# A change to a kernel

A Trainium2 kernel in raw Bass. Each change is traced through the code before it is run; then its result is given, and at the end why.

## The inputs

From the reference program:

~~~python
kernel_name = 'mk_gnn_ffn_d4_gnn_r16_22e692'
~~~

The reference program's inputs, by name, type and shape:

~~~text
x: float32 [3125, 256]
src: int32 [50000]
dst: int32 [50000]
edge_attr_256: float32 [50000, 256]
L0_gnn_W: float32 [256, 8, 32]
L0_gnn_att_src: float32 [8, 32]
L0_gnn_att_dst: float32 [8, 32]
L0_gnn_bias: float32 [256]
L0_ffn_gate_w: float32 [256, 16]
L0_ffn_gate_b: float32 [16]
L0_ffn_w1: float32 [16, 256, 512]
L0_ffn_b1: float32 [16, 512]
L0_ffn_w2: float32 [16, 512, 256]
L0_ffn_b2: float32 [16, 256]
L0_ffn_gamma: float32 [256]
L0_ffn_beta: float32 [256]
L1_gnn_W: float32 [8, 256, 32]
L1_gnn_a_src: float32 [8, 32]
L1_gnn_a_dst: float32 [8, 32]
L1_ffn_Wr: float32 [256, 8]
L1_ffn_br: float32 [8]
L1_ffn_W1: float32 [8, 256, 512]
L1_ffn_b1: float32 [8, 512]
L1_ffn_W2: float32 [8, 512, 256]
L1_ffn_b2: float32 [8, 256]
L1_ffn_gamma: float32 [256]
L1_ffn_beta: float32 [256]
L2_gnn_W1: float32 [256, 8, 32]
L2_gnn_a_src1: float32 [8, 32]
L2_gnn_a_dst1: float32 [8, 32]
L2_gnn_b1: float32 [256]
L2_gnn_W2: float32 [256, 1, 256]
L2_gnn_a_src2: float32 [1, 256]
L2_gnn_a_dst2: float32 [1, 256]
L2_gnn_b2: float32 [256]
L2_ffn_W_gat: float32 [256, 16]
L2_ffn_att_src: float32 [4, 4]
L2_ffn_att_dst: float32 [4, 4]
L2_ffn_b_gat: float32 [16]
L2_ffn_ln_gamma: float32 [16]
L2_ffn_ln_beta: float32 [16]
L2_ffn_W1: float32 [4, 256, 512]
L2_ffn_b1: float32 [4, 512]
L2_ffn_W2: float32 [4, 512, 256]
L2_ffn_b2: float32 [4, 256]
L2_ffn_edge_index: int32 [2, 65536]
L3_gnn_Wq: float32 [256, 256]
L3_gnn_bq: float32 [256]
L3_gnn_Wk: float32 [256, 256]
L3_gnn_bk: float32 [256]
L3_gnn_Wv: float32 [256, 256]
L3_gnn_bv: float32 [256]
L3_gnn_We: float32 [256, 256]
L3_gnn_Ws: float32 [256, 256]
L3_gnn_bs: float32 [256]
L3_ffn_Wr: float32 [256, 8]
L3_ffn_br: float32 [8]
L3_ffn_W1: float32 [8, 256, 256]
L3_ffn_b1: float32 [8, 256]
L3_ffn_g1: float32 [8, 256]
L3_ffn_be1: float32 [8, 256]
L3_ffn_m1: float32 [8, 256]
L3_ffn_v1: float32 [8, 256]
L3_ffn_W2: float32 [8, 256, 256]
L3_ffn_b2: float32 [8, 256]
L3_ffn_g2: float32 [8, 256]
L3_ffn_be2: float32 [8, 256]
L3_ffn_m2: float32 [8, 256]
L3_ffn_v2: float32 [8, 256]
L3_ffn_Wo: float32 [8, 256, 256]
L3_ffn_bo: float32 [8, 256]
~~~

## The kernel

This version passes the check below. Parts that the changes do not touch are left out, as marked.

~~~python
import math
from contextlib import ExitStack
import numpy as np
import concourse.bass as bass
from concourse import mybir
F32 = mybir.dt.float32
BF16 = mybir.dt.bfloat16
I32 = mybir.dt.int32
U32 = mybir.dt.uint32
ALU = mybir.AluOpType
ACT = mybir.ActivationFunctionType
AX = mybir.AxisListType
P = 128
N_NODES = 3125
D = 256
DC = D // P
NT = -(-N_NODES // P)
NPAD = NT * P
LAST = N_NODES - (NT - 1) * P
N_EDGES = 50000
HEADS = 8
C = D // HEADS
ROW = D + HEADS
STEPS = (N_EDGES + NT * (P - 1)) // P + 1
BATCH = 8
SLOTS = 4
KK = P // HEADS
# ... lines 28 to 33 stand in the diff
NEG = -1.0e30
UN = 5
assert NT % UN == 0
CK = 16
# ... lines 38 to 41 left out
PIECES = 3
MOE_T = (2 * NPAD + MOE_E * (P - 1)) // P
HC = C + 1
HW = HEADS * HC
RW = HW + HEADS
assert STEPS % (2 * CK) == 0 and CK * HEADS == P and CK == 4 * GR
class Phase:
    def __init__(self, nc, name):
        self.nc, self.name, self.stack = nc, name, ExitStack()
# ... lines 51 to 55 left out
    def sb(self, name, shape, dt=F32):
        return self.stack.enter_context(self.nc.sbuf_tensor(f"{self.name}_{name}", shape, dt))
    def psum(self, name, shape, dt=F32):
        return self.stack.enter_context(self.nc.psum_tensor(f"{self.name}_{name}", shape, dt))
    def sem(self, name):
        return self.stack.enter_context(self.nc.semaphore(f"{self.name}_{name}"))
class Chain:
    def __init__(self, eng, sem):
        self.eng, self.sem, self.n = eng, sem, 0
# ... lines 65 to 110 left out
            def _(sp):
                full = (NT - 1) * P
                sp.dma_start(K.x[:, 0:NT - 1, :], x_in[0:full, :].rearrange("(t p) d -> p t d", p=P)).then_inc(x_in_sem, 16)
                sp.wait_ge(x_zero, 1)
                sp.dma_start(K.x[0:LAST, NT - 1, :], x_in[full:N_NODES, :]).then_inc(x_in_sem, 16)
                sp.wait_ge(x_in_sem, 32)
def edge_schedule(nc, K, src, dst, unused_rows):
    G4 = 4
    KP = STEPS // G4
    NCH, CH = 125, N_EDGES // 125
    SHIFTS = 7
    with Phase(nc, "sched") as ph:
        pad_d = [nc.dram_tensor(f"{s}_pad", (EPAD // P, P), I32, kind="Internal").ap() for s in ("src", "dst")]
# ... lines 124 to 159 left out
        rows = ph.sb("rows", [KP, G4, 2, P])
# ... lines 161 to 169 left out
        last = ph.sb("last", [KP, G4, P])
# ... lines 171 to 175 left out
        pads, ld, made, dv, offs, rdy = (ph.sem(s) for s in ("pads", "ld", "made", "dv", "offs", "rdy"))
# ... lines 177 to 180 left out
        with nc.Block() as block:
# ... lines 182 to 234 left out
            def _(act):
                act.wait_ge(zeros_set, 1)
                for n in range(16):
                    act.dma_start(unused_rows.rearrange("r d -> (r d)").rearrange("(n p q) -> n p q", n=16, p=P)[n], zeros[:]).then_inc(zeroed, 16)
                act.wait_ge(zeroed, 256)
# ... lines 240 to 336 left out
            def _(pe):
# ... lines 338 to 340 left out
                for n, frm in enumerate((rel, bad, None, idc, last)):
# ... lines 342 to 345 left out
                    for g in range(G4):
                        rows_of = rows[:, g, 0, :] if frm is None else frm[:, g, :]
                        turned = nc.tensor.transpose(ps_tab[:, g * KP:(g + 1) * KP], rows_of, K.ident[0:KP, 0:KP])
                    turned.then_inc(tab_done, 1)
def norm_stats(nc, dve, ch, y, ph, stats_done, var_ready, std_ready, eps, stat, mean, rstd, a, b):
    with dve.Fori(0, NT // UN) as i:
        for u in range(UN):
            nc.vector.bn_stats(stat[:, bass.ds(i * UN + u, 1), :].rearrange("p a s -> p (a s)"),
# ... lines 354 to 360 stand in the diff
    ch.link(nc.vector.scalar_tensor_tensor(rstd[:], b[:], 0.25, b[:], ALU.mult, ALU.mult))
# ... lines 362 to 368 stand in the diff
    ch.link(nc.vector.tensor_scalar(b[:], b[:], -0.5, 1.5, ALU.mult, ALU.add))
    ch.link(nc.vector.tensor_tensor(rstd[:], b[:], rstd[:], ALU.mult))
def norm_and_transpose(nc, K, name, y, xn, xnT, norm=True):
    with Phase(nc, name) as ph:
        stat = ph.sb("stat", [P, NT, 6])
        mean, rstd, a, b = (ph.sb(s, [P, NT]) for s in ("mean", "rstd", "a", "b"))
        ps = [ph.psum(f"ps{u}", [P, DC, P]) for u in range(UN)]
        stats_done, var_ready, std_ready, dv, xn_ready, turned, kept = (
            ph.sem(s) for s in ("stats_done", "var_ready", "std_ready", "dv", "xn_ready", "turned", "kept"))
        with nc.Block() as block:
# ... lines 379 to 391 left out
            def _(pe):
                for t in range(NT):
# ... lines 394 to 399 left out
                    last.then_inc(turned, 1)
            @block.scalar
            def _(act):
                if norm:
                    act.wait_ge(var_ready, 1)
                    nc.scalar.activation(b[:], a[:], ACT.Sqrt).then_inc(std_ready, 1)
                with act.Fori(0, NT // UN) as i:
# ... lines 407 to 412 stand in the diff
            return stack.enter_context(nc.sbuf_tensor(name, shape, dt))
        self.x = sb("x", [P, NT, D])
        self.ident = sb("ident", [P, P])
        self.ones = sb("ones", [P, P])
        self.col = sb("col", [P, P])
        self.row = sb("row", [P, 1])
# ... lines 419 to 433 left out
        self.of_tile = sb("of_tile", [P, CK])
        self.of_head = sb("of_head", [P, HEADS])
# ... lines 436 to 442 stand in the diff
        prod = ph.sb("prod", [P, 2, DC, D])
# ... lines 444 to 449 stand in the diff
        with nc.Block() as block:
            @block.gpsimd
            def _(pool):
                nc.gpsimd.memset(h[:, :, 0:HW].rearrange("p t (h c) -> p t h c", c=HC)[:, :, :, C], 1.0).then_inc(ones_set, 1)
            @block.sync
            def _(sp):
# ... lines 456 to 464 left out
                with sp.Fori(0, NT // UN) as i:
                    sp.wait_ge(h_kept, i * UN + UN)
                    sp.dma_start(h_rows[bass.ds(i * UN * P, UN * P), :].rearrange("(t p) d -> p t d", p=P),
                                 h[:, bass.ds(i * UN, UN), 0:RW]).then_inc(stored, 16)
                sp.wait_ge(stored, 16 * (NT // UN))
# ... lines 470 to 476 stand in the diff
                        ch.note(nc.vector.tensor_tensor(prod[:, a, c, :], w[:, c, 0:D], a_b[:, a, :], ALU.mult))
# ... lines 478 to 481 left out
                for a in range(2):
# ... lines 483 to 488 stand in the diff
                for j in range(PIECES):
                    piece = adp[:, 0:NT, j, :]
# ... lines 491 to 494 left out
                if own is not None:
                    ch.link(nc.vector.tensor_tensor(own[:], h[:, :, HW:RW], near, ALU.add))
# ... lines 497 to 504 stand in the diff
                        last = nc.tensor.matmul(ps[t % UN][:], xnT[:, c, t * P:(t + 1) * P], w[:, c, :], start=(c == 0), stop=(c == DC - 1))
# ... lines 506 to 517 stand in the diff
    MW = HW + (HEADS if loops else 0)
    NG4 = CK // GR
# ... lines 520 to 522 left out
    with Phase(nc, name) as ph:
# ... lines 524 to 529 left out
        lg = ph.sb("lg", [P, 2, CK, HEADS])
# ... lines 531 to 535 left out
        top = ph.sb("top", [HEADS, 2, 2 * CK])
# ... lines 537 to 570 left out
            def _(sp):
                for c in range(NCK):
                    if c >= 2:
                        sp.wait_ge(hotT_built, c - 1)
                    sp.dma_start(rel_b[:, c % 2, :], over_partitions(K.rel_rows[c * CK:(c + 1) * CK, :].rearrange("s e -> (s e)"))).then_inc(rel_in[c % 2], 16)
# ... lines 576 to 814 left out
    _, ids = nc.values_load_multi_w_load_instructions(K.blk_row[0:1, bass.ds(c * CK, CK)], engines=(engine,), min_val=0, max_val=NT,
                                                            skip_runtime_bounds_check_because="edge_schedule counts the blocks that a step is past: 0 to NT whatever the edges are")
    return ids
def segment_softmax(nc, K, name, L):
    with Phase(nc, name) as ph:
# ... lines 820 to 831 left out
        PAIR = 4
        ps = [ph.psum(f"ps{u}", [P, PAIR, P]) for u in range(2)]
# ... lines 834 to 836 left out
        turned, lt_kept, dv, col_ready, row_ready, carry_ready, init_ready, maxed, turned2, L_less, ex = (
            ph.sem(s) for s in ("turned", "lt_kept", "dv", "col_ready", "row_ready", "carry_ready", "init_ready", "maxed", "turned2", "L_less", "ex"))
        groups = [range(g, min(g + PAIR, RUN)) for g in range(0, RUN, PAIR)]
# ... lines 840 to 842 left out
            def _(sp):
                for kk in range(KK):
                    sp.dma_start(keys[kk * HEADS:(kk + 1) * HEADS, :],
                                 over_partitions(K.keys_d[0, kk * RUNE:kk * RUNE + RUNE + 2], HEADS)).then_inc(keyin, 16)
# ... lines 847 to 874 left out
            def _(pool):
                for q, gs in enumerate(groups):
                    nc.gpsimd.tensor_copy(ft[:, gs[0] * P:(gs[-1] + 1) * P].rearrange("p (g k h) -> p g k h", k=KK, h=HEADS),
                                          by_run[:, gs[0]:gs[-1] + 1]).then_inc(packed, 1)
            @block.scalar
            def _(act):
                for q, gs in enumerate(groups):
                    act.wait_ge(turned, q + 1)
                    nc.scalar.copy(lt[:, gs[0] * P:(gs[-1] + 1) * P].rearrange("p (g e) -> p g e", e=P), ps[q % 2][:, 0:len(gs), :]).then_inc(lt_kept, 1)
                act.wait_ge(L_less, len(groups))
                nc.scalar.activation(L[:], L[:], ACT.Exp)
# ... lines 886 to 928 left out
def aggregate_values(nc, K, name, L, accs, edge_rows):
    assert CK == 2 * BATCH
    with Phase(nc, name) as ph:
# ... lines 932 to 934 left out
        PSL = 8
        ps = [ph.psum(f"ps{m}", [P, ROW]) for m in range(PSL)]
# ... lines 937 to 940 left out
            def _(sp):
                for n in range(NB):
                    if n >= SLOTS:
                        sp.wait_ge(weighed, n - SLOTS + 1)
                    sp.dma_start(stage[:, n % SLOTS], edge_rows[n * BATCH:(n + 1) * BATCH].rearrange("s p d -> p s d")).then_inc(gathered[n % SLOTS], 16)
# ... lines 946 to 973 left out
            def _(pool):
                nc.gpsimd.memset(accs[1], 0.0).then_inc(zeroed, 1)
# ... lines 976 to 997 left out
    acc = accs[0]
    with Phase(nc, name) as ph:
        r = ph.sb("r", [P, NT, HEADS])
        dv = ph.sem("dv")
# ... lines 1002 to 1013 left out
def finish_gat(nc, K, name, acc, eps, bias, out, relu=False, add=True, own_rows=None, own=None):
    with Phase(nc, name) as ph:
# ... lines 1016 to 1020 left out
        dv, bias_in, own_in, biased, to_exp, exp_made = (ph.sem(s) for s in ("dv", "bias_in", "own_in", "biased", "to_exp", "exp_made"))
        with nc.Block() as block:
            if bias is not None:
                @block.sync
                def _(sp):
                    sp.dma_start(b[:], over_partitions(bias)).then_inc(bias_in, 16)
                    if own_rows is not None:
                        sp.dma_start(own_h[:], own_rows.rearrange("(t p) d -> p t d", p=P)[:, :, 0:HW]).then_inc(own_in, 16)
            if own_rows is not None:
                @block.scalar
                def _(act):
                    act.wait_ge(to_exp, 1)
                    nc.scalar.activation(share[:], share[:], ACT.Exp).then_inc(exp_made, 1)
            if bias is not None and add and not relu:
                @block.gpsimd
                def _(pool):
                    pool.wait_ge(bias_in, 16)
                    nc.gpsimd.tensor_tensor(out[:], out[:], b[:].unsqueeze(1).to_broadcast([P, NT, D]), ALU.add).then_inc(biased, 1)
            @block.vector
            def _(dve):
# ... lines 1041 to 1043 left out
                flat = res[:, :, 0:D]
# ... lines 1045 to 1077 left out
def gat_layer(nc, K, name, w_view, att, att_heads, eps, bias, src_x=None, dst_x=None, relu=False, add=True, norm=True, loops=False):
    h_rows = nc.dram_tensor(f"{name}_h_rows", (NPAD, RW), F32, kind="Internal").ap()
    src_x = K.x if src_x is None else src_x
    dst_x = K.x if dst_x is None else dst_x
    with Phase(nc, name + "_attn") as keep:
        adp = keep.sb("adp", [P, NT + 1, PIECES, HEADS], BF16)
        own = keep.sb("own", [P, NT, HEADS]) if loops else None
# ... lines 1085 to 1092 stand in the diff
GT = 5
GN = GT * P
# ... lines 1095 to 1104 stand in the diff
            @block.sync
            def _(sp):
                sp.dma_start(w[:], wr.rearrange("(c p) e -> p c e", p=P)).then_inc(w_in, 16)
# ... lines 1108 to 1120 stand in the diff
def top2_gates(nc, K, name, lg, E, gates):
    with Phase(nc, name) as ph:
# ... lines 1123 to 1128 left out
        dv, gap_ready, exp_ready = ph.sem("dv"), ph.sem("gap_ready"), ph.sem("exp_ready")
# ... lines 1130 to 1151 left out
            def _(act):
                act.wait_ge(gap_ready, 1)
                nc.scalar.activation(gap[:], gap[:], ACT.Exp).then_inc(exp_ready, 1)
# ... lines 1155 to 1157 left out
        dv, less, ex = ph.sem("dv"), ph.sem("less"), ph.sem("ex")
# ... lines 1159 to 1169 left out
            def _(act):
                act.wait_ge(less, 1)
                nc.scalar.activation(lg[:], lg[:], ACT.Exp).then_inc(ex, 1)
def global_gates(nc, K, name, xnT, wr, br, capacity, gates, picked_w, picked):
    E = 8
# ... lines 1175 to 1183 left out
        row = ph.sb("row", [1, E + 2])
        ps = ph.psum("ps", [P, 64])
        w_in, dv, feat_ready, made, to_exp, ex, row_ready, spread = (
            ph.sem(n) for n in ("w_in", "dv", "feat_ready", "made", "to_exp", "ex", "row_ready", "spread"))
        with nc.Block() as block:
            @block.sync
            def _(sp):
                sp.dma_start(w[:], wr.rearrange("(c p) e -> p c e", p=P)).then_inc(w_in, 16)
                sp.dma_start(b[:], br.rearrange("(a e) -> a e", a=1)).then_inc(w_in, 16)
# ... lines 1193 to 1238 left out
            def _(act):
                for n in range(3):
                    act.wait_ge(to_exp, n + 1)
                    part = r[1][:] if n < 2 else r[1][:, 0:1]
                    nc.scalar.activation(part, part, ACT.Exp).then_inc(ex, 1)
def gated_bias(nc, K, name, gates, E, b2, acc, residual):
    TG = 4
# ... lines 1246 to 1249 left out
        groups = [range(g, min(g + TG, NT)) for g in range(0, NT, TG)]
        pairs = [range(t, min(t + 2, NT)) for t in range(0, NT, 2)]
        assert len(groups) < len(bank) and TG * P == 2 * D
        b_in, turned, kept, made, added = (ph.sem(n) for n in ("b_in", "turned", "kept", "made", "added"))
        with nc.Block() as block:
            @block.sync
            def _(sp):
                sp.dma_start(b[:], b2).then_inc(b_in, 16)
# ... lines 1258 to 1272 left out
            def _(act):
                for g, ts in enumerate(groups):
                    act.wait_ge(turned, g + 1)
                    nc.scalar.copy(gT[:, ts[0]:ts[-1] + 1, :].rearrange("e t p -> e (t p)"), bank[g][0:E, 0:len(ts) * P]).then_inc(kept, 1)
# ... lines 1277 to 1286 left out
def experts(nc, K, name, xnT, acc, gates, E, w1, b1, w2, func, F, picked=None, af=None):
# ... lines 1288 to 1301 left out
        claimed, h_made, h_kept, y_done, added = (ph.sem(n) for n in ("claimed", "h_made", "h_kept", "y_done", "added"))
# ... lines 1303 to 1395 left out
    E = MOE_E
# ... lines 1397 to 1405 left out
        keep = ph.sb("keep", [P, E, NT])
        upto = ph.sb("upto", [P, E, NT])
        at = ph.sb("at", [P, NT, E])
# ... lines 1409 to 1419 left out
        last = ph.sb("last", [1, E])
        ps_within = ph.psum("ps_within", [P, NT, E])
        ps_total = ph.psum("ps_total", [P, NT, E])
        dv, gap_ready, exp_ready, both_made, counted = (ph.sem(s) for s in ("dv", "gap_ready", "exp_ready", "both_made", "counted"))
# ... lines 1424 to 1482 left out
            def _(act):
                act.wait_ge(gap_ready, 1)
                nc.scalar.activation(gap[:], gap[:], ACT.Exp).then_inc(exp_ready, 1)
            @block.tensor
            def _(pe):
                pe.wait_ge(both_made, 1)
                nc.tensor.matmul(ps_within[:].rearrange("p t e -> p (t e)"), later[:], both[:].rearrange("p t e -> p (t e)"), start=True, stop=True)
                nc.tensor.matmul(ps_total[:].rearrange("p t e -> p (t e)"), K.ones[:], both[:].rearrange("p t e -> p (t e)"), start=True, stop=True).then_inc(counted, 1)
def dispatch_pairs(nc, K, name, gates, b2, slot, acc, pair_rows):
    E = MOE_E
# ... lines 1493 to 1495 left out
        ps = [ph.psum(f"ps{m}", [P, D]) for m in range(4)]
        psg = [ph.psum(f"psg{m}", [E, P]) for m in range(4)]
        sent = [ph.sem(f"sent{g}") for g in range(NT // UN)]
        b_in, turned, kept, made, added = (ph.sem(n) for n in ("b_in", "turned", "kept", "made", "added"))
        with nc.Block() as block:
            @block.gpsimd
            def _(pool):
                for t in range(NT):
                    for a in range(2):
                        nc.gpsimd.indirect_dma_start(out=pair_rows, out_offset=bass.IndirectOffsetOnAxis(ap=slot[:, a, t:t + 1], axis=0),
                                                     in_=acc[:, t, :], in_offset=None).then_inc(sent[t // UN], 16)
                for g in range(NT // UN):
                    pool.wait_ge(sent[g], 32 * UN)
            @block.sync
            def _(sp):
                sp.dma_start(b[:], b2).then_inc(b_in, 16)
# ... lines 1512 to 1525 left out
            def _(act):
                for t in range(NT):
                    act.wait_ge(turned, t + 1)
                    nc.scalar.copy(gT[:, t, :], psg[t % 4][:]).then_inc(kept, 1)
            @block.vector
            def _(dve):
                for t in range(NT):
                    dve.wait_ge(sent[t // UN], 32 * UN)
                    dve.wait_ge(made, t + 1)
                    nc.vector.tensor_tensor(acc[:, t, :], acc[:, t, :], ps[t % 4][:], ALU.add).then_inc(added, 1)
def sorted_experts(nc, K, name, plan, pair_rows, out_rows, w1, b1, w2, func):
    E, F, R, NB = MOE_E, 512, MOE_R, 4
# ... lines 1538 to 1555 left out
        w_in, b_in, w_ready, x_turned, x_kept, h_made, h_kept, h_turned, hT_made, y_made, y_kept = (
            ph.sem(n) for n in ("w_in", "b_in", "w_ready", "x_turned", "x_kept", "h_made", "h_kept", "h_turned", "hT_made", "y_made", "y_kept"))
# ... lines 1558 to 1688 left out
            def _(sp):
                af.load(sp)
            @block.gpsimd
            def _(pool):
                for n in range(2 * NT):
                    t, a = n // 2, n % 2
                    if n >= NB:
                        pool.wait_ge(added, n - NB + 1)
                    nc.gpsimd.indirect_dma_start(out=y[:, n % NB, :], out_offset=None, in_=out_rows,
                                                 in_offset=bass.IndirectOffsetOnAxis(ap=slot[:, a, t:t + 1], axis=0)).then_inc(y_in[n % NB], 16)
# ... lines 1699 to 1713 left out
    def __init__(self, ph):
        self.expert = ph.sb("tile_expert", [1, MOE_T], I32)
        self.shelf = ph.sb("tile_shelf", [1, MOE_T], I32)
        self.need = ph.sb("tile_need", [1, MOE_T], I32)
        self.last = ph.sb("expert_last", [1, MOE_E], I32)
class Affine:
    def __init__(self, nc, ff, gamma, beta):
        self.nc, self.gamma, self.beta = nc, gamma, beta
        self.stat = ff.sb("stat", [P, NT, 6])
        self.gb = ff.sb("gb", [P, 2, D])
    def sems(self, ph):
        self.gb_in, self.stats_done = ph.sem("gb_in"), ph.sem("stats_done")
# ... lines 1726 to 1731 left out
    def stats(self, y, t):
        self.nc.vector.bn_stats(self.stat[:, t, :], y[:, t, :])
def norm_affine_add(nc, K, name, y, af):
    with Phase(nc, name) as ph:
        stat, gb = af.stat, af.gb
        mean, rstd, a, b = (ph.sb(s, [P, NT]) for s in ("mean", "rstd", "a", "b"))
        var_ready, std_ready, dv, scaled = (ph.sem(s) for s in ("var_ready", "std_ready", "dv", "scaled"))
        with nc.Block() as block:
            @block.vector
            def _(dve):
                ch = Chain(dve, dv)
                row_scales(nc, dve, ch, var_ready, std_ready, 1e-5, stat, mean, rstd, a, b)
                with dve.Fori(0, NT // UN) as i:
                    for u in range(UN):
                        t = bass.ds(i * UN + u, 1)
                        flat = y[:, t, :].rearrange("p a s -> p (a s)")
# ... lines 1748 to 1754 left out
            def _(act):
                act.wait_ge(var_ready, 1)
                nc.scalar.activation(b[:], a[:], ACT.Sqrt).then_inc(std_ready, 1)
# ... lines 1758 to 1761 left out
            def _(dve):
                nc.vector.tensor_tensor(K.x[:], K.x[:], y[:], ALU.add)
def edge_layer(nc, K, name, w, b, edge_attr):
    SCALE = 1.0 / math.sqrt(C)
    kv_rows = nc.dram_tensor(f"{name}_kv_rows", (NPAD, 2 * D), F32, kind="Internal").ap()
    val_rows = nc.dram_tensor(f"{name}_val_rows", (STEPS, P, D), F32, kind="Internal").ap()
    with Phase(nc, name + "_attn") as keep:
        L = keep.sb("L", [P, STEPS, HEADS])
        with Phase(nc, name + "_q") as qk:
# ... lines 1771 to 1791 stand in the diff
        with nc.Block() as block:
            @block.sync
            def _(sp):
# ... lines 1795 to 1797 left out
                for t in range(NT):
                    sp.wait_ge(kept, 2 * t + 2)
                    sp.dma_start(kv_rows[t * P:(t + 1) * P, :], kv[:, t % 2, :]).then_inc(stored[t % 2], 16)
                for m in range(2):
# ... lines 1802 to 1809 stand in the diff
                        for a, n in enumerate(pair):
# ... lines 1811 to 1819 stand in the diff
                    nc.vector.tensor_tensor(q[:, t, :], ps[2 * (t % 2)][:, 0, :], bs[:, 0, :], ALU.add).then_inc(added, 1)
                    nc.vector.tensor_tensor(K.x[:, t, :], K.x[:, t, :], ps[2 * (t % 2)][:, 1, :], ALU.add).then_inc(kept, 1)
# ... lines 1822 to 1824 left out
                    nc.vector.tensor_tensor(kv[:, t % 2, :].rearrange("p (a f) -> p a f", a=2), ps[2 * (t % 2) + 1][:], bs[:, 1:3, :], ALU.add).then_inc(kept, 1)
# ... lines 1826 to 1995 left out
def three_layer_experts(nc, K, name, xnT, acc, gates, E, w, vec):
# ... lines 1997 to 2001 left out
    with Phase(nc, name) as ph:
# ... lines 2003 to 2013 left out
        v_in, dv, var_ready, std_ready, vec_ready, claimed, h_made, h_kept, y_done, added, pair_set = (
            ph.sem(n) for n in ("v_in", "dv", "var_ready", "std_ready", "vec_ready", "claimed", "h_made", "h_kept", "y_done", "added", "pair_set"))
# ... lines 2016 to 2018 left out
        with nc.Block() as block:
# ... lines 2020 to 2105 left out
            def _(act):
# ... lines 2107 to 2109 left out
                def pair(j):
                    act.wait_ge(pair_set, j * 4 + 4)
                    for v in range(PER):
                        u = j * PER + v
                        act.wait_ge(y_done, u * GT + (Y0 - GT))
                        for l in range(2):
                            for n in range(TA):
                                f, half = n // 2, n % 2
                                act.wait_ge(h_made, u * (2 * TA) + l * TA + n + 1)
                                nc.scalar.activation(hT[l][:, v % 2, f, half * HALF:(half + 1) * HALF], psa[n % NA][:], ACT.Relu,
                                                     bias=sc_pair[:, 1, l, v // NG, f:f + 1], scale=sc_pair[:, 0, l, v // NG, f:f + 1]).then_inc(h_kept, 1)
                pairs(act, pair)
G_EDGES = 65536
GH, GE = 4, 4
GV = GH * GE + GH
# ... lines 2125 to 2140 stand in the diff
        a_b = ph.sb("a_b", [P, 2, W])
        prod = ph.sb("prod", [P, 2, DC, W])
        top = ph.sb("top", [P, GH])
        top_h = ph.sb("top_h", [GH, 1])
# ... lines 2145 to 2150 stand in the diff
        w_in, w_ready, dv, made, top_ready, turned, diag_ready, spread, nb_ready, stored = (
            ph.sem(s) for s in ("w_in", "w_ready", "dv", "made", "top_ready", "turned", "diag_ready", "spread", "nb_ready", "stored"))
        with nc.Block() as block:
            @block.sync
            def _(sp):
                sp.dma_start(w[:, :, 0:W], w_gat.rearrange("(c p) f -> p c f", p=P)).then_inc(w_in, 16)
                for a in range(2):
                    sp.dma_start(a_b[:, a], over_partitions(att[a])).then_inc(w_in, 16)
                sp.wait_ge(nb_ready, 1)
                sp.dma_start(src_rows.rearrange("(t p) f -> p t f", p=P), nb[:, :, 0:GV]).then_inc(stored, 16)
                sp.wait_ge(stored, 16)
# ... lines 2162 to 2167 stand in the diff
                        ch.note(nc.vector.tensor_tensor(prod[:, a, c], w[:, c, 0:W], a_b[:, a], ALU.mult))
# ... lines 2169 to 2174 stand in the diff
                ch.settle()
                nc.vector.tensor_reduce(top[:], nb[:, :, W:GV].rearrange("p t h -> p h t"), AX.X, ALU.max).then_inc(top_ready, 1)
                dve.wait_ge(turned, 1)
                ch.link(nc.vector.tensor_reduce(top_h[:], ps_t[:], AX.X, ALU.max))
                nc.vector.tensor_scalar(diag[:], K.ident[0:GH, 0:GH], top_h[:], None, ALU.mult).then_inc(diag_ready, 1)
                dve.wait_ge(spread, 1)
                ch.link(nc.vector.tensor_copy(top_all[:], ps_b[:]))
# ... lines 2182 to 2191 stand in the diff
                pe.wait_ge(top_ready, 1)
                nc.tensor.transpose(ps_t[:], top[:], K.ident[:]).then_inc(turned, 1)
                pe.wait_ge(diag_ready, 1)
                nc.tensor.matmul(ps_b[:], K.ones[0:GH, :], diag[:], start=True, stop=True).then_inc(spread, 1)
def gate_edges(nc, K, name, edge_index, nb, top, src_rows, agg):
# ... lines 2197 to 2199 left out
    HALF = GB // 2
    with Phase(nc, name) as ph:
# ... lines 2202 to 2223 left out
        ps = ph.psum("ps", [P, NT, GV])
# ... lines 2225 to 2227 left out
        e_in, dv, tables, lo_made, lo_turned, loT_made, lo_sent, ad_made, weighed, z_made, p_made, wide_made, summed, loops, total, zm = (
            ph.sem(s) for s in ("e_in", "dv", "tables", "lo_made", "lo_turned", "loT_made", "lo_sent", "ad_made", "weighed", "z_made", "p_made",
                                "wide_made", "summed", "loops", "total", "zm"))
# ... lines 2231 to 2389 left out
        r, mean, var, std = (ph.sb(s, [P, NT]) for s in ("r", "mean", "var", "std"))
        den = ph.sb("den", [P, NT, GH])
        lg = ph.sb("lg", [P, NT, 8])
        v_in, dv, var_ready, std_ready = (ph.sem(s) for s in ("v_in", "dv", "var_ready", "std_ready"))
        with nc.Block() as block:
            @block.sync
            def _(sp):
                for n, v in enumerate((b_gat, gamma, beta)):
                    sp.dma_start(vb[:, n], over_partitions(v)).then_inc(v_in, 16)
# ... lines 2399 to 2401 left out
                def rows(n):
                    return vb[:, n].unsqueeze(1).to_broadcast([P, NT, W])
# ... lines 2404 to 2429 left out
            def _(act):
                act.wait_ge(var_ready, 1)
                nc.scalar.activation(std[:], var[:], ACT.Sqrt).then_inc(std_ready, 1)
        top2_gates(nc, K, name + "_top2", lg, 8, gates)
def gnn_moe_program(nc, I, out):
    with ExitStack() as stack:
        stack.enter_context(nc.allow_non_contiguous_dma(reason="small tables and transposed vectors"))
        K = Kept(nc, stack)
# ... lines 2438 to 2444 left out
        def flat(a):
            return a.rearrange("h f -> (h f)")
        def feed_forward(name, body):
# ... lines 2448 to 2454 stand in the diff
                  I["L0_gnn_bias"], relu=True)
# ... lines 2456 to 2462 stand in the diff
            sorted_experts(nc, K, "l0_experts", plan, pair_rows, out_rows, I["L0_ffn_w1"], I["L0_ffn_b1"], I["L0_ffn_w2"], ACT.Relu)
            af = Affine(nc, ff, I["L0_ffn_gamma"], I["L0_ffn_beta"])
# ... lines 2465 to 2467 left out
        clear_semaphores(nc)
        gat_layer(nc, K, "l1", heads_view(I["L1_gnn_W"]), [flat(I["L1_gnn_a_src"]), flat(I["L1_gnn_a_dst"])], HEADS, 1e-8, None)
# ... lines 2470 to 2475 stand in the diff
            af = Affine(nc, ff, I["L1_ffn_gamma"], I["L1_ffn_beta"])
            experts(nc, K, "l1_experts", xnT, acc, pw, 2, I["L1_ffn_W1"], I["L1_ffn_b1"], I["L1_ffn_W2"], ACT.Gelu, 512, picked, af)
# ... lines 2478 to 2480 left out
        with Phase(nc, "l2") as l2p:
# ... lines 2482 to 2484 left out
            gat_layer(nc, K, "l2b", rows_view(I["L2_gnn_W2"]), [flat(I["L2_gnn_a_src2"]), flat(I["L2_gnn_a_dst2"])], 1, 1e-16,
                      I["L2_gnn_b2"], src_x=mid, norm=False, loops=True)
# ... lines 2487 to 2493 stand in the diff
            add_to_x(nc, K, "l2_out", acc)
# ... lines 2495 to 2497 left out
        edge_layer(nc, K, "l3", {n: I["L3_gnn_W" + n] for n in "qkves"}, {n: I["L3_gnn_b" + n] for n in "qkvs"}, I["edge_attr_256"])
# ... lines 2499 to 2505 stand in the diff
                                {n: I["L3_ffn_" + n] for n in ("b1", "g1", "be1", "m1", "v1", "b2", "g2", "be2", "m2", "v2")})
# ... lines 2507 to 2512 left out
                def _(sp):
                    full = (NT - 1) * P
                    sp.dma_start(out[0:full, :].rearrange("(t p) d -> p t d", p=P), K.x[:, 0:NT - 1, :]).then_inc(out_stored, 16)
                    sp.dma_start(out[full:N_NODES, :], K.x[0:LAST, NT - 1, :]).then_inc(out_stored, 16)
                    sp.wait_ge(out_stored, 32)
# ... lines 2518 to 2532 left out
~~~

## The check

Each version is built for the chip and then run in the instruction-level simulator with its race detector on. The run must end, and the outputs must be finite and agree with the reference within bounds. A version can fail by a data race, a semaphore race, a deadlock, NaN or inf, wrong values, a read of memory that it has not written, or a refusal by the build. The simulator fills memory that was never written with NaN and refuses most reads of bytes that still belong to an earlier tile.

## Change 1, to the kernel above

~~~diff
--- before.py
+++ after.py
@@ -28,6 +28,9 @@
 RUN = STEPS // KK
 RUNE = RUN * P
 NB = STEPS // BATCH
+HEAD_TILES = 10
+AHEAD = 2
+NORM_GROUPS = [range(0, HEAD_TILES), range(HEAD_TILES, NT)]
 assert STEPS == 416 and STEPS % (BATCH * SLOTS) == 0 and STEPS % KK == 0
 TAB = STEPS + BATCH
 EPAD = (STEPS + NT + 2) * P
@@ -354,7 +357,7 @@
                                y[:, bass.ds(i * UN + u, 1), :].rearrange("p a s -> p (a s)")).then_inc(stats_done, 1)
     dve.wait_ge(stats_done, NT)
     row_scales(nc, dve, ch, var_ready, std_ready, eps, stat, mean, rstd, a, b)
-def row_scales(nc, dve, ch, var_ready, std_ready, eps, stat, mean, rstd, a, b):
+def row_scales(nc, dve, ch, var_ready, std_ready, eps, stat, mean, rstd, a, b, turn=1):
     ch.note(nc.vector.tensor_tensor(a[:], stat[:, :, 1], stat[:, :, 4], ALU.add))
     ch.link(nc.vector.tensor_tensor(b[:], stat[:, :, 1], stat[:, :, 4], ALU.subtract))
     ch.note(nc.vector.tensor_scalar(mean[:], a[:], 0.5, None, ALU.mult))
@@ -362,7 +365,7 @@
     ch.link(nc.vector.tensor_tensor(a[:], stat[:, :, 2], stat[:, :, 5], ALU.add))
     ch.link(nc.vector.scalar_tensor_tensor(b[:], a[:], 1.0 / D, rstd[:], ALU.mult, ALU.add))
     nc.vector.tensor_scalar(a[:], b[:], eps, None, ALU.add).then_inc(var_ready, 1)
-    dve.wait_ge(std_ready, 1)
+    dve.wait_ge(std_ready, turn)
     ch.link(nc.vector.reciprocal(rstd[:], b[:]))
     ch.link(nc.vector.tensor_tensor(b[:], rstd[:], rstd[:], ALU.mult))
     ch.link(nc.vector.tensor_tensor(b[:], b[:], a[:], ALU.mult))
@@ -407,6 +410,44 @@
                     for u in range(UN):
                         act.wait_ge(turned, i * UN + u + 1)
                         nc.scalar.copy(xnT[:, :, bass.ds((i * UN + u) * P, P)], ps[u][:]).then_inc(kept, 1)
+class TileNorm:
+    def __init__(self, nc, ph, y, xn, xnT, eps, groups, depth, ident):
+        self.nc, self.y, self.xn, self.xnT, self.eps, self.groups, self.ident = nc, y, xn, xnT, eps, groups, ident
+        self.stat = ph.sb("norm_stat", [P, NT, 6])
+        self.mean, self.rstd, self.a, self.b = (ph.sb("norm_" + s, [P, NT]) for s in ("mean", "rstd", "a", "b"))
+        self.ps = [ph.psum(f"ps_turned{u}", [P, DC, P]) for u in range(depth)]
+        self.stats_done, self.var_ready, self.std_ready, self.dv, self.xn_ready, self.turned, self.kept = (
+            ph.sem("norm_" + s) for s in ("stats_done", "var_ready", "std_ready", "dv", "xn_ready", "turned", "kept"))
+        self.chain = None
+    def stats(self, dve, g):
+        if self.chain is None:
+            self.chain = Chain(dve, self.dv)
+        for t in self.groups[g]:
+            self.nc.vector.bn_stats(self.stat[:, t, :], self.y[:, t, :]).then_inc(self.stats_done, 1)
+    def rows(self, dve, g):
+        ts = self.groups[g]
+        at = slice(ts[0], ts[-1] + 1)
+        dve.wait_ge(self.stats_done, ts[-1] + 1)
+        row_scales(self.nc, dve, self.chain, self.var_ready, self.std_ready, self.eps, self.stat[:, at, :],
+                   self.mean[:, at], self.rstd[:, at], self.a[:, at], self.b[:, at], g + 1)
+        for t in ts:
+            self.nc.vector.tensor_scalar(self.xn[:, t, :], self.y[:, t, :], self.mean[:, t:t + 1], self.rstd[:, t:t + 1],
+                                         ALU.subtract, ALU.mult).then_inc(self.xn_ready, 1)
+    def root(self, act, g):
+        at = slice(self.groups[g][0], self.groups[g][-1] + 1)
+        act.wait_ge(self.var_ready, g + 1)
+        self.nc.scalar.activation(self.b[:, at], self.a[:, at], ACT.Sqrt).then_inc(self.std_ready, 1)
+    def turn(self, pe, t, ready=True):
+        if ready:
+            pe.wait_ge(self.xn_ready, t + 1)
+        if t >= len(self.ps):
+            pe.wait_ge(self.kept, t + 1 - len(self.ps))
+        for c in range(DC):
+            last = self.nc.tensor.transpose(self.ps[t % len(self.ps)][:, c, :], self.xn[:, t, c * P:(c + 1) * P], self.ident)
+        last.then_inc(self.turned, 1)
+    def keep(self, act, t):
+        act.wait_ge(self.turned, t + 1)
+        self.nc.scalar.copy(self.xnT[:, :, t * P:(t + 1) * P], self.ps[t % len(self.ps)][:]).then_inc(self.kept, 1)
 class Kept:
     def __init__(self, nc, stack):
         def sb(name, shape, dt=F32):
@@ -436,7 +477,7 @@
         self.head_of = sb("head_of", [HEADS, CK, HEADS])
         self.keys_d = nc.dram_tensor("keys", (1, STEPS * P + 2), F32, kind="Internal").ap()
         self.rel_rows = nc.dram_tensor("rel_rows", (STEPS, P), BF16, kind="Internal").ap()
-def project(nc, K, name, xnT, w_view, att, att_heads, h_rows, adp, own):
+def norm_project(nc, K, name, y, xn, xnT, norm, w_view, att, att_heads, h_rows, adp, own):
     with Phase(nc, name) as ph:
         w = ph.sb("w", [P, DC, D + 2 * HEADS])
         a_b = ph.sb("a_b", [P, 2, D])
@@ -444,6 +485,7 @@
         red = ph.sb("red", [P, 2, DC, att_heads])
         h = ph.sb("h", [P, NT, RW + HEADS])
         rest = ph.sb("rest", [P, NT, HEADS])
+        nt = TileNorm(nc, ph, y, xn, xnT, 1e-5, NORM_GROUPS, AHEAD + 1, K.ident[:])
         ps = [ph.psum(f"ps{u}", [P, D + 2 * HEADS]) for u in range(UN)]
         w_in, w_ready, dv, projected, h_kept, stored, ones_set = (
             ph.sem(s) for s in ("w_in", "w_ready", "dv", "projected", "h_kept", "stored", "ones_set"))
@@ -470,7 +512,11 @@
             @block.vector
             def _(dve):
                 ch = Chain(dve, dv)
+                if norm:
+                    nt.stats(dve, 0)
                 ch.note(nc.vector.memset(adp[:, NT], 0.0))
+                if norm:
+                    nt.rows(dve, 0)
                 dve.wait_ge(w_in, 16 * w_loads(w_view))
                 for a in range(2):
                     for c in range(DC):
@@ -483,6 +529,9 @@
                     to = w[:, :, D + a * HEADS:D + (a + 1) * HEADS]
                     frm = red[:, a] if att_heads == HEADS else red[:, a].to_broadcast([P, DC, HEADS])
                     nc.vector.tensor_copy(to, frm).then_inc(w_ready, 1)
+                if norm:
+                    nt.stats(dve, 1)
+                    nt.rows(dve, 1)
                 dve.wait_ge(h_kept, NT)
                 near = h[:, :, RW:RW + HEADS]
                 left = near
@@ -497,8 +546,13 @@
                     nc.vector.scalar_tensor_tensor(own[:], own[:], 0.2, own[:], ALU.mult, ALU.max)
             @block.tensor
             def _(pe):
+                for t in range(AHEAD):
+                    nt.turn(pe, t, norm)
                 pe.wait_ge(w_ready, 2)
                 for t in range(NT):
+                    if t + AHEAD < NT:
+                        nt.turn(pe, t + AHEAD, norm)
+                    pe.wait_ge(nt.kept, t + 1)
                     if t >= UN:
                         pe.wait_ge(h_kept, t + 1 - UN)
                     for c in range(DC):
@@ -506,12 +560,18 @@
                     last.then_inc(projected, 1)
             @block.scalar
             def _(act):
-                with act.Fori(0, NT // UN) as i:
-                    for u in range(UN):
-                        act.wait_ge(projected, i * UN + u + 1)
-                        row = h[:, bass.ds(i * UN + u, 1), :]
-                        nc.scalar.copy(row[:, :, 0:HW].rearrange("p a (h c) -> p (a h) c", c=HC)[:, :, 0:C], ps[u][:, 0:D].rearrange("p (h c) -> p h c", c=C))
-                        nc.scalar.copy(row[:, :, HW:RW + HEADS].rearrange("p a d -> p (a d)"), ps[u][:, D:D + 2 * HEADS]).then_inc(h_kept, 1)
+                if norm:
+                    nt.root(act, 0)
+                for t in range(AHEAD):
+                    nt.keep(act, t)
+                for t in range(NT):
+                    if t + AHEAD < NT:
+                        if norm and t + AHEAD == HEAD_TILES:
+                            nt.root(act, 1)
+                        nt.keep(act, t + AHEAD)
+                    act.wait_ge(projected, t + 1)
+                    nc.scalar.copy(h[:, t, 0:HW].rearrange("p (h c) -> p h c", c=HC)[:, :, 0:C], ps[t % UN][:, 0:D].rearrange("p (h c) -> p h c", c=C))
+                    nc.scalar.copy(h[:, t, HW:RW + HEADS], ps[t % UN][:, D:D + 2 * HEADS]).then_inc(h_kept, 1)
 def w_loads(w_view):
     return sum(len(w_view(c)) for c in range(DC)) + 2
 def gat_edges(nc, K, name, h_rows, adp, acc, loops):
@@ -1085,8 +1145,7 @@
         with Phase(nc, name + "_nodes") as nodes:
             xnT = nodes.sb("xnT", [P, DC, NPAD])
             xn = nodes.sb("xn", [P, NT, D]) if norm else src_x
-            norm_and_transpose(nc, K, name + "_norm", src_x, xn, xnT, norm)
-            project(nc, K, name + "_proj", xnT, w_view, att, att_heads, h_rows, adp, own)
+            norm_project(nc, K, name + "_proj", src_x, xn, xnT, norm, w_view, att, att_heads, h_rows, adp, own)
         acc = keep.sb("acc", [P, NT + 1, HW + (HEADS if loops else 0)])
         gat_edges(nc, K, name + "_edges", h_rows, adp, acc, loops)
         finish_gat(nc, K, name + "_fin", acc, eps, bias, dst_x, relu, add, h_rows if loops else None, own)
@@ -1095,10 +1154,11 @@
 HALF = GN // 2
 NG = NT // GT
 Y0 = 2 * NG * GT
-def router_logits(nc, K, name, xnT, wr, br, E, lg):
+def norm_router(nc, K, name, y, xn, xnT, wr, br, E, lg):
     with Phase(nc, name) as ph:
         w = ph.sb("w", [P, DC, E])
         b = ph.sb("b", [P, E])
+        nt = TileNorm(nc, ph, y, xn, xnT, 1e-5, NORM_GROUPS, AHEAD + 1, K.ident[:])
         ps = ph.psum("ps", [P, NT, E])
         w_in, made = ph.sem("w_in"), ph.sem("made")
         with nc.Block() as block:
@@ -1108,13 +1168,28 @@
                 sp.dma_start(b[:], over_partitions(br)).then_inc(w_in, 16)
             @block.tensor
             def _(pe):
+                for t in range(AHEAD):
+                    nt.turn(pe, t)
                 pe.wait_ge(w_in, 32)
                 for t in range(NT):
+                    if t + AHEAD < NT:
+                        nt.turn(pe, t + AHEAD)
+                    pe.wait_ge(nt.kept, t + 1)
                     for c in range(DC):
                         last = nc.tensor.matmul(ps[:, t, :], xnT[:, c, t * P:(t + 1) * P], w[:, c, :], start=(c == 0), stop=(c == DC - 1))
                 last.then_inc(made, 1)
+            @block.scalar
+            def _(act):
+                for t in range(NT):
+                    for g, ts in enumerate(NORM_GROUPS):
+                        if t == ts[0]:
+                            nt.root(act, g)
+                    nt.keep(act, t)
             @block.vector
             def _(dve):
+                for g in range(len(NORM_GROUPS)):
+                    nt.stats(dve, g)
+                    nt.rows(dve, g)
                 dve.wait_ge(w_in, 32)
                 dve.wait_ge(made, 1)
                 nc.vector.tensor_tensor(lg[:], ps[:], b[:].unsqueeze(1).to_broadcast([P, NT, E]), ALU.add)
@@ -1771,21 +1846,20 @@
             q = qk.sb("q", [P, NT + 1, D])
             with Phase(nc, name + "_nodes") as nodes:
                 xnT = nodes.sb("xnT", [P, DC, NPAD])
-                with Phase(nc, name + "_xn") as xnp:
-                    xn = xnp.sb("xn", [P, NT, D])
-                    norm_and_transpose(nc, K, name + "_norm", K.x, xn, xnT)
-                node_projections(nc, K, name + "_proj", xnT, w, b, q, kv_rows)
+                xn = nodes.sb("xn", [P, NT, D])
+                node_projections(nc, K, name + "_proj", xn, xnT, w, b, q, kv_rows)
             edge_values(nc, K, name + "_edge", w["e"], edge_attr, kv_rows, val_rows, q, L, SCALE)
         segment_softmax(nc, K, name + "_soft", L)
         accs = [keep.sb(f"acc{n}", [P, NT + 1, ROW])[:] for n in range(2)]
         aggregate_values(nc, K, name + "_agg", L, accs, val_rows)
         finish_edges(nc, K, name + "_fin", accs, 1e-16)
-def node_projections(nc, K, name, xnT, w, b, q, kv_rows):
+def node_projections(nc, K, name, xn, xnT, w, b, q, kv_rows):
     order = ["q", "k", "v", "s"]
     with Phase(nc, name) as ph:
         ws = ph.sb("w", [P, len(order), DC, D])
         bs = ph.sb("b", [P, len(order), D])
         kv = ph.sb("kv", [P, 2, 2 * D])
+        nt = TileNorm(nc, ph, K.x, xn, xnT, 1e-5, NORM_GROUPS, AHEAD + 1, K.ident[:])
         ps = [ph.psum(f"ps{m}", [P, 2, D]) for m in range(4)]
         w_in, made, kept, added = (ph.sem(s) for s in ("w_in", "made", "kept", "added"))
         stored = [ph.sem(f"stored{m}") for m in range(2)]
@@ -1802,8 +1876,13 @@
                     sp.wait_ge(stored[m], 16 * ((NT + 1 - m) // 2))
             @block.tensor
             def _(pe):
+                for t in range(AHEAD):
+                    nt.turn(pe, t)
                 pe.wait_ge(w_in, 32 * len(order))
                 for t in range(NT):
+                    if t + AHEAD < NT:
+                        nt.turn(pe, t + AHEAD)
+                    pe.wait_ge(nt.kept, t + 1)
                     if t >= 2:
                         pe.wait_ge(kept, 2 * t - 2)
                     for m, pair in enumerate(((0, 3), (1, 2))):
@@ -1811,9 +1890,20 @@
                             for c in range(DC):
                                 last = nc.tensor.matmul(ps[2 * (t % 2) + m][:, a, :], xnT[:, c, t * P:(t + 1) * P], ws[:, n, c, :], start=(c == 0), stop=(c == DC - 1))
                         last.then_inc(made, 1)
+            @block.scalar
+            def _(act):
+                for t in range(NT):
+                    for g, ts in enumerate(NORM_GROUPS):
+                        if t == ts[0]:
+                            nt.root(act, g)
+                    nt.keep(act, t)
             @block.vector
             def _(dve):
                 nc.vector.memset(q[:, NT, :], 0.0)
+                for g in range(len(NORM_GROUPS)):
+                    nt.stats(dve, g)
+                    nt.rows(dve, g)
+                dve.wait_ge(nt.xn_ready, NT)
                 dve.wait_ge(w_in, 32 * len(order))
                 for t in range(NT):
                     dve.wait_ge(made, 2 * t + 1)
@@ -2125,16 +2215,16 @@
 GTILES = G_EDGES // P
 GB = 8
 SHIFT_ROOM = 50.0
-def gate_graph(nc, K, name, xnT, w_gat, att, b_gat, gamma, beta, edge_index, gates):
+def gate_graph(nc, K, name, y, xn, xnT, w_gat, att, b_gat, gamma, beta, edge_index, gates):
     src_rows = nc.dram_tensor(f"{name}_src_rows", (NPAD, GV), F32, kind="Internal").ap()
     with Phase(nc, name) as keep:
         nb = keep.sb("nb", [P, NT, GV + 2 * GH])
         agg = keep.sb("agg", [P, NT, GV])
         top = keep.sb("top", [P, GH])
-        gate_nodes(nc, K, name + "_nodes", xnT, w_gat, att, nb, top, src_rows)
+        gate_nodes(nc, K, name + "_nodes", y, xn, xnT, w_gat, att, nb, top, src_rows)
         gate_edges(nc, K, name + "_edges", edge_index, nb, top, src_rows, agg)
         gate_scores(nc, K, name + "_scores", agg, b_gat, gamma, beta, gates)
-def gate_nodes(nc, K, name, xnT, w_gat, att, nb, top_all, src_rows):
+def gate_nodes(nc, K, name, y, xn, xnT, w_gat, att, nb, top_all, src_rows):
     W = GH * GE
     with Phase(nc, name) as ph:
         w = ph.sb("w", [P, DC, GV + GH])
@@ -2145,6 +2235,7 @@
         diag = ph.sb("diag", [GH, GH])
         z = ph.sb("z", [P, NT, GH])
         HB = 13
+        nt = TileNorm(nc, ph, y, xn, xnT, 1e-5, NORM_GROUPS, AHEAD + 1, K.ident[:])
         ps = [ph.psum(f"ps{m}", [P, HB, GV + GH]) for m in range(2)]
         ps_t = ph.psum("ps_t", [GH, P])
         ps_b = ph.psum("ps_b", [P, GH])
@@ -2162,6 +2253,8 @@
             @block.vector
             def _(dve):
                 ch = Chain(dve, dv)
+                nt.stats(dve, 0)
+                nt.rows(dve, 0)
                 dve.wait_ge(w_in, 48)
                 for a in range(2):
                     for c in range(DC):
@@ -2169,6 +2262,8 @@
                 ch.settle()
                 for a in range(2):
                     nc.vector.tensor_reduce(w[:, :, W + a * GH:W + (a + 1) * GH], prod[:, a].rearrange("p c (h f) -> p c h f", h=GH), AX.X, ALU.add).then_inc(w_ready, 1)
+                nt.stats(dve, 1)
+                nt.rows(dve, 1)
                 dve.wait_ge(made, 1)
                 ch.note(nc.vector.tensor_copy(nb[:, 0:HB, 0:GV + GH], ps[0][:]))
                 ch.note(nc.vector.tensor_copy(nb[:, HB:NT, 0:GV + GH], ps[1][:, 0:NT - HB, :]))
@@ -2182,10 +2277,22 @@
                 ch.link(nc.vector.tensor_tensor(z[:], nb[:, :, GV:GV + GH], top_all[:].unsqueeze(1).to_broadcast([P, NT, GH]), ALU.add))
                 ch.link(nc.vector.scalar_tensor_tensor(nb[:, :, GV + GH:GV + 2 * GH], z[:], 0.2, z[:], ALU.mult, ALU.max))
                 nc.vector.tensor_scalar(nb[:, :, GV + GH:GV + 2 * GH], nb[:, :, GV + GH:GV + 2 * GH], SHIFT_ROOM, None, ALU.subtract).then_inc(nb_ready, 1)
+            @block.scalar
+            def _(act):
+                for t in range(NT):
+                    for g, ts in enumerate(NORM_GROUPS):
+                        if t == ts[0]:
+                            nt.root(act, g)
+                    nt.keep(act, t)
             @block.tensor
             def _(pe):
+                for t in range(AHEAD):
+                    nt.turn(pe, t)
                 pe.wait_ge(w_ready, 2)
                 for t in range(NT):
+                    if t + AHEAD < NT:
+                        nt.turn(pe, t + AHEAD)
+                    pe.wait_ge(nt.kept, t + 1)
                     for c in range(DC):
                         last = nc.tensor.matmul(ps[t // HB][:, t % HB, :], xnT[:, c, t * P:(t + 1) * P], w[:, c, :], start=(c == 0), stop=(c == DC - 1))
                 last.then_inc(made, 1)
@@ -2448,7 +2555,6 @@
             with Phase(nc, name) as ff:
                 acc = ff.sb("acc", [P, NT, D])
                 xnT = ff.sb("xnT", [P, DC, NPAD])
-                norm_and_transpose(nc, K, name + "_norm", K.x, acc, xnT)
                 body(ff, acc, xnT)
         clear_semaphores(nc)
         gat_layer(nc, K, "l0", rows_view(I["L0_gnn_W"]), [flat(I["L0_gnn_att_src"]), flat(I["L0_gnn_att_dst"])], HEADS, 1e-16,
@@ -2456,7 +2562,7 @@
         def l0(ff, acc, xnT):
             E = 16
             g, lg = ff.sb("g", [P, NT, E]), ff.sb("lg", [P, NT, E])
-            router_logits(nc, K, "l0_route", xnT, I["L0_ffn_gate_w"], I["L0_ffn_gate_b"], E, lg)
+            norm_router(nc, K, "l0_route", K.x, acc, xnT, I["L0_ffn_gate_w"], I["L0_ffn_gate_b"], E, lg)
             w, slot, plan = ff.sb("w", [P, 2, NT]), ff.sb("slot", [P, 2, NT], U32), PairPlan(ff)
             route_pairs(nc, K, "l0_pairs", lg, g, w, slot, plan)
             dispatch_pairs(nc, K, "l0_send", g, I["L0_ffn_b2"], slot, acc, pair_rows)
@@ -2470,6 +2576,7 @@
         def l1(ff, acc, xnT):
             E = 8
             g, pw, picked = ff.sb("g", [P, NT, E]), ff.sb("pw", [P, NT, 2]), ff.sb("picked", [1, 2], I32)
+            norm_and_transpose(nc, K, "l1f_norm", K.x, acc, xnT)
             capacity = float(math.ceil(N_NODES * 1.25 / E))
             global_gates(nc, K, "l1_route", xnT, I["L1_ffn_Wr"], I["L1_ffn_br"], capacity, g, pw, picked)
             gated_bias(nc, K, "l1_b2", g, E, I["L1_ffn_b2"], acc, True)
@@ -2487,7 +2594,7 @@
         def l2(ff, acc, xnT):
             E = 8
             g = ff.sb("g", [P, NT, E])
-            gate_graph(nc, K, "l2_gate", xnT, I["L2_ffn_W_gat"], [flat(I["L2_ffn_att_src"]), flat(I["L2_ffn_att_dst"])],
+            gate_graph(nc, K, "l2_gate", K.x, acc, xnT, I["L2_ffn_W_gat"], [flat(I["L2_ffn_att_src"]), flat(I["L2_ffn_att_dst"])],
                        I["L2_ffn_b_gat"], I["L2_ffn_ln_gamma"], I["L2_ffn_ln_beta"], I["L2_ffn_edge_index"], g)
             gated_bias(nc, K, "l2_b2", g[:, :, 0:GE], GE, I["L2_ffn_b2"], acc, False)
             experts(nc, K, "l2_experts", xnT, acc, g, GE, I["L2_ffn_W1"], I["L2_ffn_b1"], I["L2_ffn_W2"], ACT.Gelu, 512)
@@ -2499,7 +2606,7 @@
         def l3(ff, acc, xnT):
             E = 8
             g, lg = ff.sb("g", [P, NT, E]), ff.sb("lg", [P, NT, E])
-            router_logits(nc, K, "l3_route", xnT, I["L3_ffn_Wr"], I["L3_ffn_br"], E, lg)
+            norm_router(nc, K, "l3_route", K.x, acc, xnT, I["L3_ffn_Wr"], I["L3_ffn_br"], E, lg)
             softmax_gates(nc, K, "l3_soft", lg, E, g)
             gated_bias(nc, K, "l3_bo", g, E, I["L3_ffn_bo"], acc, False)
             three_layer_experts(nc, K, "l3_experts", xnT, acc, g, E, [I["L3_ffn_" + n] for n in ("W1", "W2", "Wo")],
~~~

### Trace

1. The diff, in order.
- Constants: `HEAD_TILES = 10`, `AHEAD = 2`, `NORM_GROUPS` = tiles 0..9 and 10..24 (NT = 25).
- `row_scales` gains `turn`, used in `dve.wait_ge(std_ready, turn)`.
- `TileNorm`: stat and four [P, NT] tiles, `depth` PSUM tiles of [P, 2, 128], seven semaphores `norm_*`, and methods for DVE, ACT and PE.
- `project` becomes `norm_project`: the norm moves into its block, 3 more PSUM tiles, and ACT's Fori is unrolled.
- `gat_layer`: one call replaces two.
- `norm_router`: PE turns ahead, ACT roots and keeps, DVE does both groups.
- Edge layer: `xn` lives in `nodes`; `node_projections` receives the same norm and an ACT stream.
- `gate_nodes`: same, with DVE split around the weight preparation.
- `feed_forward` loses its norm; l1 calls `norm_and_transpose` itself; l0, l2 and l3 pass `K.x, acc, xnT`.

2. PSUM space. `norm_project` holds 3 tiles of 1024 B and 5 tiles `[P, D + 2 * HEADS]` = 272 fp32 = 1088 B. Would tiles straddle or share banks? The unchanged kernel already has five 1088 B tiles, each taking whole matmul outputs. Packed back to back, the second would span bytes 1088..2175 and cross 2048, which the Trainium skill's PSUM page forbids for a matmul output. So each tile starts in its own bank, giving 3 + 5 = 8 banks, the limit exactly. `node_projections` needs 3 + 4 = 7. `gate_nodes` needs 3 + 2 + 1 + 1 = 7. `norm_router` needs 3 + 1. All fit.

3. SBUF. `TileNorm` adds 600 + 4 * 100 = 1000 B per partition. In the edge layer `xn` (25600 B) now stands beside w (8192), b (4096) and kv (4096). With K.x, q (26624), xnT (25600) and L (13312), the visible total is about 134 KB; the rest of `Kept` is partly left out, so no exact sum can be formed, though room looks ample.

4. Group arithmetic in `row_scales`. Group 0 uses columns 0..9 and group 1 columns 10..24, so a, b, mean and rstd do not overlap. `rows` waits `stats_done` for `ts[-1] + 1`: 10, then 25. DVE raises `var_ready` to 1, then 2. ACT's `root` waits `g + 1` and raises `std_ready` to 1, then 2. DVE waits `turn` = 1, then 2. The final `ch.link` precedes the `xn` writes. Chain's body is left out, but the chain is one object on its own semaphore `norm_dv`. Operands are fp32 SBUF with [P, 1] scalars, which are legal on DVE.

5. Transpose slots. `turn(T)` for T >= 3 waits `kept` >= T - 2, so tile T - 3, the slot's former holder, has been copied. T = 3 waits 1; T = 12 waits 10; T = 24 waits 22. `keep(t)` waits `turned` t + 1 on the last transpose. PE reads `xnT` tile t only after `nt.kept` t + 1. Both `c` transposes land in the slot before the increment, since matmuls complete in order. No overlap remains.

6. `norm_project`, schedule by hand. PE: turn 0, turn 1, `w_ready` 2, then at t: turn t + 2, `nt.kept` t + 1, `h_kept` t - 4 when t >= 5, matmuls. ACT: root 0, keep 0, keep 1, then at t: keep t + 2, `projected` t + 1, two copies. DVE needs only `std_ready` 1 before `w_ready`, so PE enters the loop. Group 1: does DVE's wait for `std_ready` 2 resolve? ACT calls `root(act, 1)` at t = 8, after `projected` 8. PE reaches matmul 7 needing `h_kept` 3 and `turned` 10, all from group 0. DVE needs nothing of PE in between. At t = 8 PE waits `xn_ready` 11, which follows. At t = 24 PE needs `h_kept` 20, given by ACT trip 19. This resolves. With `norm` false, `root` and the `xn_ready` waits both vanish together.

7. `norm_router`. PE in its loop waits only on `xn_ready`, `nt.kept` and `w_in`. ACT reaches `root(1)` at t = 10 after keep 9, which needs turn 9, issued at PE's t = 7 with group 0 rows. Nothing there waits on DVE's evacuation, because `ps` holds all 25 results. `gate_nodes` is alike: `w_ready` comes before `nt.stats(dve, 1)`, and `made` is raised once at the end. Both run through. The router's start flags come only when no group is open in its bank; the transposes fall between groups.

8. `node_projections`. Here PE does wait on DVE within the loop: `if t >= 2: pe.wait_ge(kept, 2 * t - 2)`. That `kept` is the phase's own semaphore, raised by the `nc.vector.tensor_tensor(...)` lines that evacuate `ps`, not `norm_kept`. Those lines stand in DVE's loop after both groups of `stats` and `rows` and after `dve.wait_ge(nt.xn_ready, NT)`. Can DVE get there?
- DVE: `rows(dve, 0)` passes with `std_ready` 1. `rows(dve, 1)` raises `var_ready` to 2 and waits `std_ready` 2.
- ACT: root 0 at t = 0, then keep 0, 1, 2, ... and root 1 only at t == 10, so after keep 9, which waits `turned` 10.
- PE: turn 0, turn 1, weights. t = 0: turn 2, `nt.kept` 1, matmuls. t = 1: turn 3, `nt.kept` 2, matmuls. t = 2: turn 4, `nt.kept` 3, then `kept` >= 2.

9. Values at that point: `turned` = 5, so ACT finishes keep 4 and waits for 6. `kept` = 0, so PE is held. PE would have to reach t = 7 to issue turn 9. DVE waits on `std_ready` 2 and cannot evacuate. The cycle is PE → DVE (`kept`) → ACT (`std_ready` 2) → PE (`turned`). Could another engine raise `kept`? The printed increments are all on DVE; SP only waits for it. The omitted 1822-1824 sit inside that same DVE loop. No schedule avoids the cycle, as each stream is in order.

10. Remaining places. l1 keeps a separate `norm_and_transpose` before `global_gates`. l2 and l3 write `acc` and `xnT` within the gate phase before `gated_bias` and the experts. The write of `K.x` in the edge layer is guarded by `xn_ready` NT, but it is never reached.

11. Weighing. Layers 0 to 2 show no fault in the printed lines. The edge layer stops at PE tile 2 on every schedule. The forecast is a deadlock in `node_projections`, with DVE waiting for the second root, ACT for the sixth transpose, and PE for DVE's first evacuation.

Verdict before the run: it deadlocks (chance of passing: 3 in 100).

### Result

The version deadlocked.

~~~text
DeadlockException: Deadlock detected!
simulate(): machine quiescent with 61 timeline(s) still parked — deadlock:
  core 0 I-42796: parked on SemWait { wait: SyncWait { sync_type: semaphore, id: 191, ant_name: Some("l3_proj_kept"), wait_mode: sem_ge_imm, wait_value: Some(2), wait_reg: None }, receive_overhead_ns: 0 }
  core 0 I-42887: parked on SemWait { wait: SyncWait { sync_type: semaphore, id: 191, ant_name: Some("l3_proj_kept"), wait_mode: sem_ge_imm, wait_value: Some(2), wait_reg: None }, receive_overhead_ns: 29 }
  core 0 I-43210: parked on SemWait { wait: SyncWait { sync_type: semaphore, id: 216, ant_name: Some("l3_proj_norm_turned"), wait_mode: sem_ge_imm, wait_value: Some(6), wait_reg: None }, receive_overhead_ns: 8 }
[cut]
~~~

## Trying a fix

Steps 8 and 9 found it: `l3_proj_norm_turned` 6 is ACT's keep 5; the two waits for `l3_proj_kept` 2 fit PE at tile 2 and SP's first store. The excerpt is cut before any wait for `std_ready` 2.

~~~diff
--- before.py
+++ after.py
@@ -1893,8 +1893,7 @@
             @block.scalar
             def _(act):
+                for g in range(len(NORM_GROUPS)):
+                    nt.root(act, g)
                 for t in range(NT):
-                    for g, ts in enumerate(NORM_GROUPS):
-                        if t == ts[0]:
-                            nt.root(act, g)
                     nt.keep(act, t)
             @block.vector
~~~

Both roots now precede every keep in `node_projections`. DVE reaches `var_ready` 2 needing only `std_ready` 1, so `std_ready` 2 no longer depends on PE; DVE can then evacuate and PE can pass tile 2. Each `std_ready` increment still follows the wait that precedes it, and no space is added. The router and gate phases have no such wait on DVE inside PE's loop. What remains is a fault later in layer 3 that the deadlock hid. Chance of passing: 90 in 100.

The patched version passed the check.

The pass confirms that the ring in `node_projections` is broken and that no later part of layer 3 hid a failure; the patched version was not run on a chip. It cures the fault. It gives up some overlap: ACT's keep 0 now waits for `var_ready` 2, so group 1's statistics precede every copy there. Evacuating early tiles before `nt.rows(dve, 1)`, with the `xn_ready` wait cut to those tiles, would be another place to mend; it was not tried.

## Why change 1 failed

The deciding rule comes from the code: an increment that another engine waits for must not be queued behind a wait that can pass only after that increment. The Trainium skill's PSUM page says ScalarE and VectorE queues are strict FIFO and that matmuls keep program order, so a chip would hang as well; not run there. In the earlier kernel `norm_and_transpose` was a separate block called before `node_projections`.

The trace in hindsight. The forecast was right, and by the real cause; steps 8 and 9 decided it and hold. Step 2 rested on an inferred placement of one tile per bank, step 3 on a partial sum (recounted at 134120 B), step 4 on the left-out body of `Chain`, and step 9 on left-out lines inside DVE's loop. Two details are wrong without bearing on the result: step 6 has DVE need only `std_ready` 1 before `w_ready`, though it also waits for `w_in`, and step 7 puts PE's `w_in` wait inside the loop, though it stands before it. The stop in `l3_proj`, and the pass of the patched version, settle that the build accepts the space and that the layers before it, with their late second root, run through in the simulator.

To carry over. When a group-wise norm is merged into a block whose PE loop waits for DVE to evacuate PSUM, check that no root that DVE needs before that evacuation is queued on ACT behind copies of tiles that PE can turn only after it. Trace it in each block, since the same ACT loop is safe in the router and gate phases, where PE needs no DVE evacuation and nothing else from DVE behind the second root before it has turned group 0's tiles.
